# Two-layer graph network with sorted-edge aggregation and layer normalisation

A Trainium2 kernel in raw Bass, and a series of changes to it. Each change is traced through the code, then its result is given.

The Vector engine (DVE) sorts edge keys held in `K` and `KT`, with tensor-engine (PE) transposes between row and column phases, and derives index tables, segment flags and a `plan` from the sorted order. A layer-0 loop of `STEPS` = 49 steps gathers edge pairs on GPSIMD, transposes them on PE, forms segmented sums and maxima by DVE scans and means from the sums, runs a two-layer MLP and scatters the results into `node_rows`. A layer-1 loop gathers node rows, normalises them into `x1`, sums them by segment, applies a linear layer and scatters into `g_table`. The final normalisation of output tiles is interleaved into that loop where `plan` says that a tile is settled, and the remaining tiles run in a trailing loop, with the last tile directly after it. Each engine has its own instruction stream, and counted semaphores order them against each other and DVE against itself.

## The inputs

The reference program's inputs, by name, type and shape:

~~~text
x: float32 [100000, 64]
src: int32 [50000]
dst: int32 [50000]
edge_attr_32: float32 [50000, 32]
L0_gnn_u: float32 [16, 1]
L0_gnn_W1: float32 [97, 128]
L0_gnn_b1: float32 [128]
L0_gnn_W2: float32 [128, 64]
L0_gnn_b2: float32 [64]
L1_gnn_W: float32 [64, 64]
L1_gnn_b: float32 [64]
~~~

## The kernel

This version passes the check below. Parts that the changes do not touch are left out, as marked.

~~~python
from contextlib import ExitStack
import numpy as np
import concourse.bass as bass
from concourse import mybir
ALU = mybir.AluOpType
ACT = mybir.ActivationFunctionType
AX_X = mybir.AxisListType.X
F32 = mybir.dt.float32
I32 = mybir.dt.int32
P = 128
NODES, FEAT = 100000, 64
EDGES, EFEAT = 50000, 32
HID = 128
EPS = 1e-5
FLT_MAX = float(np.finfo(np.float32).max)
COLS = 512
LEVELS = 16
ROW_LEVELS = 9
EDGE_PARTS = 125
EDGE_COLS = EDGES // EDGE_PARTS
PAIR_COLS = EDGE_COLS // 2
HALF = NODES // 2
CODE0 = 30 * 256
SIGN_CODE = 65536
PAIR_BITS = 15
PAD = 2.0 ** 120
SKIP = 262144.0
TILES = COLS // P
GROUPS = 98
PER = 2
STEPS = GROUPS // PER
CHUNKS = GROUPS * TILES
STEP_CHUNKS = PER * TILES
PAIR_ROW = 2 * (EFEAT + 2)
HALF_ROW = EFEAT + 2
TROWS = 16
TILE = P * TROWS
N_PAD = STEPS * TILE
LAST = NODES - (STEPS - 1) * TILE
LAST_PARTS = LAST // TROWS
LN_ROWS = STEP_CHUNKS + TROWS
assert N_PAD >= NODES and LAST_PARTS * TROWS == LAST and GROUPS * COLS >= EDGES
NO_TILE = 64
SETTLE = 2
TILE_BITS = TILE.bit_length() - 1
assert TILE == 1 << TILE_BITS
C0_EARLY = 29
def gnn_kernel(nc, x, src, dst, edge_attr, u, W1, b1, W2, b2, W, b, out):
    edge_pairs = nc.dram_tensor("edge_pairs", (EDGES // 2, PAIR_ROW), F32, kind="Internal").ap()
    node_rows = nc.dram_tensor("node_rows", (N_PAD, 2, FEAT), F32, kind="Internal").ap()
    x1_table = nc.dram_tensor("x1_table", (N_PAD, FEAT), F32, kind="Internal").ap()
    g_table = nc.dram_tensor("g_table", (N_PAD, FEAT), F32, kind="Internal").ap()
    words = nc.dram_tensor("words", (P * COLS + 2,), F32, kind="Internal").ap()
    flags = nc.dram_tensor("flags", (3, P * COLS), F32, kind="Internal").ap()
    node_halves = node_rows.rearrange("n t f -> (n t) f")
    node_pairs = node_rows.rearrange("n t f -> n (t f)")
    with ExitStack() as ctx:
        def sb(name, shape, dt=F32):
            return ctx.enter_context(nc.sbuf_tensor(name, shape, dt))
        def ps(name, shape):
            return ctx.enter_context(nc.psum_tensor(name, shape, F32))
        def sem(name):
            return ctx.enter_context(nc.semaphore(name))
# ... lines 64 to 72 left out
        K = [sb(f"K{n}", [P, COLS]) for n in range(2)]
        KT = [sb(f"KT{n}", [P, COLS]) for n in range(2)]
# ... lines 75 to 103 left out
        carry = sb("carry", [P, 1])
        row_node = sb("row_node", [1, P], I32)
        row_tile = sb("row_tile", [1, P], I32)
        settled = sb("settled", [1, STEPS])
# ... lines 108 to 161 left out
        def carve(k):
            return spare[:, k * TROWS * FEAT:(k + 1) * TROWS * FEAT].rearrange("p (c f) -> p c f", f=FEAT)
# ... lines 164 to 168 left out
        p_feat = [ps(f"p_feat{n}", [FEAT, COLS]) for n in range(PER)]
        p_hid = [ps(f"p_hid{n}", [HID, COLS]) for n in range(PER)]
        p_rows_banks = ps("p_rows", [P, PER * COLS])
        p_rows = p_rows_banks[:].rearrange("p (n t f) -> p n t f", n=PER, f=FEAT)[:, :, 0:TILES, :]
        pool_stands, pe_stands, dve_stands = sem("pool_stands"), sem("pe_stands"), sem("dve_stands")
        sp_stands, act_stands = sem("sp_stands"), sem("act_stands")
        src_in, dst_in, attr_in = sem("src_in"), sem("dst_in"), sem("attr_in")
        weights_in = sem("weights_in")
# ... lines 177 to 217 left out
        z_in, z_free = sem("z_in"), sem("z_free")
        z_added, z_squared, zvar_ready, zstd_ready, zrstd_ready, z_done = (
            sem("z_added"), sem("z_squared"), sem("zvar_ready"), sem("zstd_ready"), sem("zrstd_ready"), sem("z_done"))
        out_done = sem("out_done")
        block = ctx.enter_context(nc.Block())
        def group_of(s, n):
            g = s * PER + n
            return bass.ds(g, 1) if not isinstance(g, int) else slice(g, g + 1)
        def tile_rows(t, parts=P):
            r = t * TILE
            return slice(r, r + parts * TROWS) if isinstance(t, int) else bass.ds(r, parts * TROWS)
        def planned(tile):
            return nc.s_assert_within(tile, 0, STEPS - 2, skip_runtime_bounds_check_because=
                                      "plan holds NO_TILE or more where the branch is not taken, else a tile before the last")
        @block.sync
        def _(sp):
# ... lines 234 to 250 left out
            def first_delta(t, n):
                sp.dma_start(node_rows[tile_rows(t), 1, :].rearrange("(p c) f -> p c f", p=P),
                             c0_tile[:]).then_inc(c0_out[n], 16)
# ... lines 254 to 263 left out
            def load_flags(target, row, s, n, ready):
                at = (s * PER + n) * COLS
                cols = slice(at, at + COLS) if isinstance(at, int) else bass.ds(at, COLS)
                sp.dma_start(target, flags[row, cols].partition_broadcast(target.shape[0])).then_inc(ready[n], 16)
            def load_idx(slot, table, s, n, ready):
                sp.dma_start(slot[n][:], table[:, group_of(s, n), :].rearrange("p a t -> p (a t)")).then_inc(ready[n], 16)
# ... lines 270 to 292 left out
                        load_flags(inverse_b[n][:], 2, s, n, flags_in)
                    rows = tile_rows(s, P)
                    if isinstance(s, int) and s == STEPS - 1:
                        rows = tile_rows(s, LAST_PARTS)
                    sp.dma_start(node_rows[rows, 0, :], x[rows, :]).then_inc(x_out[0], 16)
            sp.wait_ge(idx_kept, 1)
            l0_step(0, first=True)
            l0_step(1)
            with sp.Fori(2, STEPS - 1) as s:
                l0_step(s)
            l0_step(STEPS - 1)
            l0_step(STEPS)
            sp.dma_start(node_rows[NODES:N_PAD, 0, :], x[0:N_PAD - NODES, :]).then_inc(x_out[1], 16)
            sp.wait_ge(g_idx_ready, 1)
            sp.wait_ge(dst_kept, GROUPS)
            sp.wait_ge(x_out[0], 16 * STEPS)
            sp.wait_ge(x_out[1], 16)
            for n in range(PER):
                sp.wait_ge(scattered[n], 16 * TILES * STEPS)
            def l1_load(s):
                if not (isinstance(s, int) and s == 0):
                    sp.wait_ge(l1_gathered, s * 16 * STEP_CHUNKS)
                for n in range(PER):
                    load_idx(idx_in, dst_idx, s, n, l1_in_idx)
                if not (isinstance(s, int) and s == 0):
                    sp.wait_ge(y_ready, s)
                sp.dma_start(near[:, STEP_CHUNKS:, :, :],
                             node_rows[tile_rows(s)].rearrange("(p c) t f -> p c t f", p=P)).then_inc(tile_in, 16)
            def l1_keep(s):
                sp.wait_ge(x1_ready, (s + 1) * 2)
                sp.dma_start(x1_table[tile_rows(s), :].rearrange("(p c) f -> p c f", p=P),
                             x1[:, STEP_CHUNKS:, :]).then_inc(x1_out, 16)
            def l1_flags(s):
                for n in range(PER):
                    if not (isinstance(s, int) and s == 0):
                        sp.wait_ge(aggr_ready, (s - 1) * PER + n + 1)
                    load_flags(same_b[n][:], 0, s, n, l1_flags_in)
            def l1_out(s):
                if not (isinstance(s, int) and s == 0):
                    sp.wait_ge(l1_scattered, s * 16 * STEP_CHUNKS)
                for n in range(PER):
                    load_idx(idx_out, g_idx, s, n, l1_out_idx)
            def norm_load(t):
                sp.wait_ge(z_added, t + 1)
                sp.sem_inc(sp_stands, 1)
                sp.wait_ge(x1_out, (t + 1) * 16)
                sp.sem_inc(sp_stands, 1)
                sp.dma_start(in_x1, x1_table[tile_rows(t), :].rearrange("(p c) f -> p c f", p=P)).then_inc(z_in, 16)
                sp.dma_start(in_g, g_table[tile_rows(t), :].rearrange("(p c) f -> p c f", p=P)).then_inc(z_in, 16)
            sp.wait_ge(plan_ready, 1)
            sp.wait_ge(averaged, GROUPS)
            l1_load(0)
            l1_flags(0)
            l1_out(0)
            l1_load(1)
            l1_keep(0)
            l1_flags(1)
            l1_load(2)
            l1_keep(1)
            l1_flags(2)
            with sp.Fori(2, STEPS - 1) as s:
                tile = sp.value_load(plan[0:1, bass.ds(s, 1)], min_val=0, max_val=NO_TILE + STEPS)
                l1_load(s + 1)
                with sp.If(tile < NO_TILE):
                    norm_load(planned(tile))
                with sp.Else():
                    sp.sem_inc(sp_stands, 1)
                l1_keep(s)
                l1_flags(s + 1)
                l1_out(s - 1)
            tile = sp.value_load(plan[0:1, STEPS - 1:STEPS], min_val=0, max_val=NO_TILE + STEPS)
            with sp.If(tile < NO_TILE):
                norm_load(planned(tile))
            with sp.Else():
                sp.sem_inc(sp_stands, 1)
            l1_keep(STEPS - 1)
            l1_out(STEPS - 2)
            l1_out(STEPS - 1)
            sp.wait_ge(l1_scattered, 16 * STEP_CHUNKS * STEPS)
            sp.wait_ge(x1_out, 16 * STEPS)
            done = sp.value_load(plan[0:1, STEPS:STEPS + 1], min_val=0, max_val=STEPS - 2)
            with sp.Fori(done, STEPS - 1) as t:
                norm_load(t)
            norm_load(STEPS - 1)
        @block.gpsimd
        def _(pool):
            pool.iota(pair_i[:], pattern=[[1, PAIR_COLS], [0, 2]], base=0,
                      channel_multiplier=PAIR_COLS).then_inc(pair_iota, 1)
            pool.iota(part_i[:], pattern=[[0, 1]], base=0, channel_multiplier=1).then_inc(part_iota, 1)
            pool.memset(ident[:], 0.0).then_inc(ident_zero, 1)
            pool.wait_ge(ident_zero, 1)
            pool.affine_select(out=ident[:], in_=ident[:], compare_op=ALU.not_equal, fill=1.0, base=0,
                               pattern=[[-1, P]], channel_multiplier=1).then_inc(ident_done, 1)
            def gather(n, target, table, top, ready):
                pool.sem_inc(pool_stands, 1)
                for t in range(TILES):
                    pool.indirect_dma_start(out=target(t), out_offset=None, in_=table,
                                            in_offset=bass.IndirectOffsetOnAxis(ap=idx_in[n][:, t:t + 1], axis=0),
                                            bounds_check=top, oob_is_err=False).then_inc(ready, 16)
            def scatter(n, source, table, top, ready):
                pool.sem_inc(pool_stands, 1)
                for t in range(TILES):
                    pool.indirect_dma_start(out=table, in_=source(t), in_offset=None,
                                            out_offset=bass.IndirectOffsetOnAxis(ap=idx_out[n][:, t:t + 1], axis=0),
                                            bounds_check=top, oob_is_err=False).then_inc(ready, 16)
            def l0_gather(s, first=False):
                for n in range(PER):
                    pool.wait_ge(in_idx[n], (s + 1) * 16)
                    if not first:
                        pool.wait_ge(attrs_turned, (s - 1) * PER + n + 1)
                        pool.wait_ge(dst_kept, (s - 1) * PER + n + 1)
                    gather(n, lambda t, n=n: pairs[n][:, t, :], edge_pairs, EDGES // 2 - 1, gathered[n])
            def l0_scatter(s):
                for n in range(PER):
                    pool.wait_ge(out_idx[n], (s + 1) * 16)
                    pool.wait_ge(delta_ready, s * PER + n + 1)
                    scatter(n, lambda t, n=n: delta[n][:, t, :], node_halves, 2 * N_PAD - 1, scattered[n])
# ... lines 410 to 422 left out
            def l1_gather(s, first=False):
                if not first:
                    pool.wait_ge(y_ready, s)
                for n in range(PER):
                    pool.wait_ge(l1_in_idx[n], (s + 1) * 16)
                    gather(n, lambda t, n=n: near[:, n * TILES + t, :, :].rearrange("p t f -> p (t f)"),
                           node_pairs, N_PAD - 1, l1_gathered)
            def l1_scatter(s):
                pool.wait_ge(g_ready, s + 1)
                for n in range(PER):
                    pool.wait_ge(l1_out_idx[n], (s + 1) * 16)
                    scatter(n, lambda t, n=n: delta[n][:, t, :], g_table, N_PAD - 1, l1_scattered)
# ... lines 435 to 443 left out
        def _(act):
# ... lines 445 to 458 left out
            act.dma_start(words[0:1].rearrange("(a c) -> a c", a=1), sentinel[:]).then_inc(words_out, 16)
            act.dma_start(words[P * COLS + 1:P * COLS + 2].rearrange("(a c) -> a c", a=1), sentinel[:]).then_inc(words_out, 16)
            act.wait_ge(sort_done, 1)
            act.dma_start(words[1:P * COLS + 1].rearrange("(p c) -> p c", p=P), K[1][:]).then_inc(words_out, 16)
            act.wait_ge(words_out, 48)
            act.dma_start(prev[:], words[0:P * COLS].rearrange("(p c) -> p c", p=P)).then_inc(near_words, 16)
            act.dma_start(nxt[:], words[2:P * COLS + 2].rearrange("(p c) -> p c", p=P)).then_inc(near_words, 16)
            def keep_table(n, to):
                act.wait_ge(idx_turned, n + 1)
                turned_v = p_turn[n % 2][:].rearrange("p (t g) -> p g t", t=TILES)
                act.activation(to[:], turned_v[:, 0:GROUPS, :], ACT.Copy).then_inc(idx_kept, 1)
            keep_table(0, pair_idx)
            act.wait_ge(tables, 1)
            act.dma_start(flags[0, :].rearrange("(p c) -> p c", p=P), same[:]).then_inc(flags_out, 16)
            act.dma_start(flags[1, :].rearrange("(p c) -> p c", p=P), floor_f[:]).then_inc(flags_out, 16)
            for n, to in enumerate((row_idx, node_at, twin_at)):
                keep_table(n + 1, to)
            act.wait_ge(inverse_ready, 1)
            act.dma_start(flags[2, :].rearrange("(p c) -> p c", p=P), inverse[:]).then_inc(flags_out, 16)
            def l0_hidden(s, first=False):
                for n in range(PER):
                    act.wait_ge(hid_psum, s * PER + n + 1)
                    if not first:
                        act.wait_ge(delta_psum, (s - 1) * PER + n + 1)
                    act.activation(hidden[n][:], p_hid[n][:], ACT.Relu, bias=c1[:, 0:1]).then_inc(hid_ready, 1)
                act.dma_start(g_table[tile_rows(s), :].rearrange("(p c) f -> p c f", p=P), g0_tile[:]).then_inc(g0_out, 16)
            act.wait_ge(g0_ready, 1)
            act.wait_ge(c1_ready, 1)
            l0_hidden(0, first=True)
            with act.Fori(1, STEPS) as s:
                l0_hidden(s)
            def l1_square(s):
                act.wait_ge(yc_ready, s + 1)
                act.activation(ysq[:], yc[:], ACT.Square).then_inc(ysq_ready, 1)
            def l1_deviation(s):
                act.wait_ge(yvar_ready, s + 1)
                act.activation(ystd[:], yvar[:], ACT.Sqrt, bias=eps[:, 0:1], scale=1.0 / FEAT).then_inc(ystd_ready, 1)
            def norm_square(t):
                act.wait_ge(z_added, t + 2)
                act.activation(zsq, z, ACT.Square).then_inc(z_squared, 1)
            def norm_deviation(t):
                act.wait_ge(zvar_ready, t + 1)
                act.activation(zstd[:], zvar[:], ACT.Sqrt, bias=eps[:, 0:1], scale=1.0 / FEAT).then_inc(zstd_ready, 1)
            def norm_store(t, parts=P):
                act.wait_ge(z_done, t + 2)
                act.dma_start(out[tile_rows(t, parts), :].rearrange("(p c) f -> p c f", p=parts),
                              z_out[0:parts]).then_inc(out_done, 16)
                act.wait_ge(out_done, (t + 1) * 16)
                act.sem_inc(z_free, 1)
            l1_square(0)
            l1_deviation(0)
            l1_square(1)
            act.wait_ge(gz_ready, 1)
            act.activation(gr[:], gz[:], ACT.Relu).then_inc(gr_ready, 1)
            l1_deviation(1)
            act.wait_ge(plan_ready, 1)
            act.sem_inc(z_free, 1)
            with act.Fori(2, STEPS) as s:
                tile = act.value_load(plan[0:1, bass.ds(s, 1)], min_val=0, max_val=NO_TILE + STEPS)
                l1_square(s)
                act.wait_ge(gz_ready, s)
                act.activation(gr[:], gz[:], ACT.Relu).then_inc(gr_ready, 1)
                l1_deviation(s)
                with act.If(tile < NO_TILE):
                    tile = planned(tile)
                    norm_square(tile)
                    norm_deviation(tile)
                    norm_store(tile)
                with act.Else():
                    act.sem_inc(act_stands, 1)
            act.wait_ge(gz_ready, STEPS)
            act.activation(gr[:], gz[:], ACT.Relu).then_inc(gr_ready, 1)
            done = act.value_load(plan[0:1, STEPS:STEPS + 1], min_val=0, max_val=STEPS - 2)
            with act.Fori(done, STEPS - 1) as t:
                norm_square(t)
                norm_deviation(t)
                norm_store(t)
            norm_square(STEPS - 1)
            norm_deviation(STEPS - 1)
            norm_store(STEPS - 1, LAST_PARTS)
        @block.tensor
        def _(pe):
            pe.wait_ge(c1_relu_ready, 1)
            pe.matmul(p_rows[:, 0, 0, :], c1_relu[:], w2[:], start=True, stop=True).then_inc(c0_psum, 1)
            pe.wait_ge(ident_done, 1)
            pe.wait_ge(weights_in, 16 * 8)
            pe.transpose(p_hid[0][0:FEAT, 0:FEAT], w_in[:], ident[0:FEAT, 0:FEAT]).then_inc(w_turned, 1)
            for n in range(2 * (LEVELS - ROW_LEVELS)):
                pe.wait_ge(turn_ready, n + 1)
# ... lines 548 to 564 left out
            pe.wait_ge(counts_local, 1)
            pe.transpose(p_hid[1][0:1, 0:P], count[:, COLS - 1:COLS], ident[:])
            pe.transpose(p_hid[1][0:1, P:2 * P], whole[:], ident[:])
            pe.transpose(p_hid[1][0:1, 2 * P:3 * P], node[:, 0:1], ident[:]).then_inc(counts_turned, 1)
            pe.wait_ge(rows_counted, 1)
            pe.transpose(p_hid[1][:, 3 * P:3 * P + 1], row_counts[0:1, 0:P], ident[0:1, 0:1]).then_inc(carry_turned, 1)
            def l0_turn(s, n, first=False):
                pe.wait_ge(edge_picked, s * PER + n + 1)
                if not first:
                    pe.wait_ge(maxed, (s - 1) * PER + n + 1)
                for t in range(TILES):
                    ins = pe.transpose(p_feat[n][0:EFEAT, t * P:(t + 1) * P], pairs[n][:, t, 0:EFEAT], ident[:])
                ins.then_inc(attrs_turned, 1)
            def l0_mlp_in(s, n, first=False):
                pe.wait_ge(averaged, s * PER + n + 1)
                if not first:
                    pe.wait_ge(hid_ready, (s - 1) * PER + n + 1)
                pe.matmul(p_hid[n][:], w1[:], feats[n][:], start=True, stop=True).then_inc(hid_psum, 1)
            def l0_mlp_out(s, n, first=False):
                pe.wait_ge(hid_ready, s * PER + n + 1)
                if not first:
                    pe.wait_ge(delta_ready, (s - 1) * PER + n + 1)
                for t in range(TILES):
                    ins = pe.matmul(p_rows[:, n, t, :], hidden[n][:, t * P:(t + 1) * P], w2[:],
                                    start=True, stop=True)
                ins.then_inc(delta_psum, 1)
            def l0_pe(s, first=False):
                l0_turn(s, 0, first)
                l0_mlp_in(s, 0, first)
                l0_turn(s, 1, first)
                l0_mlp_out(s, 0, first)
                l0_mlp_in(s, 1, first)
                l0_mlp_out(s, 1, first)
# ... lines 598 to 603 left out
            def l1_pe(s, first=False):
                pe.wait_ge(x1_ready, s * 2 + 1)
                for n in range(PER):
                    if not first:
                        pe.wait_ge(aggr_ready, (s - 1) * PER + n + 1)
                    pe.sem_inc(pe_stands, 1)
                    for t in range(TILES):
                        ins = pe.transpose(p_feat[n][:, t * P:(t + 1) * P], x1[:, n * TILES + t, :], ident[:])
# ... lines 612 to 625 left out
        def _(dve):
            steps = [0]
            def link(ins):
                steps[0] += 1
                ins.then_inc(sorting, 1)
                dve.wait_ge(sorting, steps[0])
            def mark(ins):
                steps[0] += 1
                ins.then_inc(sorting, 1)
            mark(dve.memset(one[:], 1.0))
            mark(dve.memset(row_counts[:, 0:1], 0.0))
            mark(dve.memset(feats[1][:, COLS - 1:COLS], 0.0))
            mark(dve.memset(aggr[1][:, COLS - 1:COLS], 0.0))
            dve.memset(eps[:], EPS).then_inc(setup, 1)
            dve.memset(sentinel[:], PAD).then_inc(setup, 1)
# ... lines 641 to 643 left out
            link(dve.tensor_copy(src_f[q, :], src_i[q, :]))
            mark(dve.tensor_scalar(low[q, :], src_f[q, :], float(HALF), float(SIGN_CODE), ALU.is_lt, ALU.mult))
            link(dve.tensor_scalar(far[q, :], src_f[q, :], HALF - 0.5, None, ALU.subtract))
            link(dve.scalar_tensor_tensor(out=far[q, :], in0=far[q, :], scalar=-1.0, in1=far[q, :],
# ... lines 648 to 665 left out
            dve.wait_ge(w_turned, 1)
            dve.tensor_copy(w_t[:], p_hid[0][0:FEAT, 0:FEAT]).then_inc(w_t_ready, 1)
            dve.wait_ge(part_iota, 1)
            for bit in range(8):
                mark(dve.tensor_scalar(bit_a[:, bit:bit + 1], part_i[:], bit, None, ALU.logical_shift_right))
            dve.wait_ge(sorting, steps[0])
            link(dve.tensor_scalar(bit_b[:], bit_a[:], 1, None, ALU.bitwise_and))
# ... lines 673 to 675 left out
            def exchange(bufs, cur, dist, mirrored=False, ends_phase=None):
                a = bufs[cur][:].rearrange("p (a t d) -> p a t d", t=2, d=dist)
                o = bufs[1 - cur][:].rearrange("p (a t d) -> p a t d", t=2, d=dist)
                left, right = a[:, :, 0, :], a[:, :, 1, :]
                back = slice(None, None, -1) if mirrored and dist > 1 else slice(None)
                dve.tensor_tensor(o[:, :, 0, :], left, right[:, :, back], ALU.min)
                ins = dve.tensor_tensor(o[:, :, 1, :], right, left[:, :, back], ALU.max)
                if ends_phase is not None:
                    ins.then_inc(ends_phase, 1)
                else:
                    link(ins)
                return 1 - cur
            cur = 1
            for level in range(1, ROW_LEVELS + 1):
                cur = exchange(K, cur, 2 ** (level - 1), mirrored=True)
                for d in range(level - 2, -1, -1):
                    cur = exchange(K, cur, 2 ** d)
            for level in range(ROW_LEVELS + 1, LEVELS + 1):
                m = level - ROW_LEVELS - 1
                dve.tensor_scalar(K[1 - cur][:], K[cur][:], flip[:, m:m + 1], None, ALU.mult).then_inc(turn_ready, 1)
                dve.wait_ge(untangled, 2 * m + 1)
                cur = 0
                for d in range(m, -1, -1):
                    cur = exchange(KT, cur, 2 ** d, ends_phase=turn_ready if d == 0 else None)
                dve.wait_ge(untangled, 2 * m + 2)
                cur = 0
                for d in range(ROW_LEVELS - 1, -1, -1):
                    cur = exchange(K, cur, 2 ** d, ends_phase=sort_done if d == 0 and level == LEVELS else None)
            dve.wait_ge(sort_done, 1)
            here = K[1]
            link(dve.tensor_scalar(code_here[:], here[:].bitcast(I32), PAIR_BITS, None, ALU.logical_shift_right))
            link(dve.tensor_scalar(pair_bits[:], here[:].bitcast(I32), 2 ** PAIR_BITS - 1, None, ALU.bitwise_and))
            dve.tensor_copy(pair_f[:], pair_bits[:]).then_inc(pairs_known, 1)
            link(dve.tensor_scalar(lower[:], code_here[:], float(SIGN_CODE), None, ALU.is_ge))
            link(dve.scalar_tensor_tensor(out=off[:], in0=lower[:], scalar=float(-SIGN_CODE), in1=code_here[:],
                                          op0=ALU.mult, op1=ALU.add))
            link(dve.tensor_scalar(back2[:], off[:], 2.0, 1.0 - 2 * CODE0, ALU.mult, ALU.add))
            link(dve.tensor_tensor(back2[:], back2[:], lower[:], ALU.mult))
            link(dve.scalar_tensor_tensor(out=node[:], in0=off[:], scalar=float(HALF - CODE0), in1=back2[:],
                                          op0=ALU.add, op1=ALU.subtract))
            dve.wait_ge(near_words, 32)
            mark(dve.tensor_scalar(code_prev[:], prev[:].bitcast(I32), PAIR_BITS, None, ALU.logical_shift_right))
            link(dve.tensor_scalar(code_next[:], nxt[:].bitcast(I32), PAIR_BITS, None, ALU.logical_shift_right))
            mark(dve.tensor_tensor(same[:], code_here[:], code_prev[:], ALU.is_equal))
            mark(dve.tensor_tensor(ends[:], code_here[:], code_next[:], ALU.is_equal))
            link(dve.tensor_tensor(twin[:], here[:], prev[:], ALU.is_equal))
            link(dve.tensor_scalar(floor_f[:], same[:], 2.0, -1.0, ALU.mult, ALU.add))
            link(dve.tensor_scalar(floor_f[:], floor_f[:], FLT_MAX, None, ALU.mult))
            link(dve.tensor_scalar(skip[:], ends[:], SKIP, 1.0, ALU.mult, ALU.add))
            dve.scalar_tensor_tensor(out=row_f[:], in0=node[:], scalar=2.0, in1=skip[:],
                                     op0=ALU.mult, op1=ALU.add).then_inc(tables, 1)
            mark(dve.memset(settled[:], 0.0))
            mark(dve.memset(normed[:, 0:1], 0.0))
            ones = one[:, 0:1].broadcast_to([P, COLS])
            mark(dve.tensor_tensor_scan(count[:], same[:], ones, 0.0, ALU.mult, ALU.add))
            dve.tensor_reduce(whole[:], same[:], AX_X, ALU.min).then_inc(counts_local, 1)
            dve.wait_ge(counts_turned, 1)
            mark(dve.tensor_copy(row_node[:], p_hid[1][0:1, 2 * P:3 * P]))
            link(dve.tensor_copy(row_ends[:], p_hid[1][0:1, 0:2 * P]))
            dve.tensor_tensor_scan(row_counts[:, 1:P + 1], row_ends[:, P:2 * P], row_ends[:, 0:P], 0.0,
                                   ALU.mult, ALU.add).then_inc(rows_counted, 1)
            link(dve.tensor_scalar(row_tile[:], row_node[:], TILE_BITS, None, ALU.logical_shift_right))
            first_rows = slice(PER, PER * (STEPS - SETTLE), PER)
            link(dve.tensor_copy(settled[:, SETTLE + 1:STEPS], row_tile[:, first_rows]))
            link(dve.tensor_tensor_scan(normed[:, 1:STEPS + 1], one[0:1, 0:1].broadcast_to([1, STEPS]), settled[:],
                                        0.0, ALU.add, ALU.min))
            link(dve.tensor_tensor(idle[:], normed[:, 0:STEPS], normed[:, 1:STEPS + 1], ALU.is_equal))
            mark(dve.scalar_tensor_tensor(out=plan[:, 0:STEPS], in0=idle[:], scalar=float(NO_TILE), in1=normed[:, 0:STEPS],
                                          op0=ALU.mult, op1=ALU.add))
            dve.tensor_copy(plan[:, STEPS:STEPS + 1], normed[:, STEPS:STEPS + 1]).then_inc(plan_ready, 1)
            dve.wait_ge(carry_turned, 1)
            link(dve.tensor_copy(carry[:], p_hid[1][:, 3 * P:3 * P + 1]))
            link(dve.tensor_tensor_scan(count[:], same[:], ones, carry[:, 0:1], ALU.mult, ALU.add))
            dve.reciprocal(inverse[:], count[:]).then_inc(inverse_ready, 1)
            def l0_pick(s, n):
                g = s * PER + n
                at = group_of(s, n)
                dve.wait_ge(gathered[n], (s + 1) * 16 * TILES)
                dve.tensor_tensor(wrong[n][:], pairs[n][:, :, EFEAT + 1], node_at[:, at, :].rearrange("p a t -> p (a t)"),
                                  ALU.not_equal).then_inc(edge_known, 1)
                dve.wait_ge(edge_known, g + 1)
                dve.tensor_tensor(odd[n][:], wrong[n][:], twin_at[:, at, :].rearrange("p a t -> p (a t)"),
                                  ALU.max).then_inc(edge_odd, 1)
                dve.wait_ge(edge_odd, g + 1)
                dve.sem_inc(dve_stands, 1)
                dve.copy_predicated(out=pairs[n][:, :, 0:HALF_ROW], mask=odd[n][:].unsqueeze(2).broadcast_to([P, TILES, HALF_ROW]),
                                    data=pairs[n][:, :, HALF_ROW:PAIR_ROW]).then_inc(edge_picked, 1)
                dve.wait_ge(edge_picked, g + 1)
                dve.tensor_copy(dst_idx[:, at, :].rearrange("p a t -> p (a t)"), pairs[n][:, :, EFEAT]).then_inc(dst_kept, 1)
            def l0_scan(s, n, first=False):
                g = s * PER + n
                dve.wait_ge(attrs_turned, g + 1)
                dve.wait_ge(flags_in[n], (s + 1) * 48)
                if not first:
                    dve.wait_ge(hid_psum, (s - 1) * PER + n + 1)
                if not (first and n == 0):
                    dve.wait_ge(maxed, g)
                dve.tensor_tensor_scan(feats[n][0:EFEAT, :], same_b[n][0:EFEAT, :], p_feat[n][0:EFEAT, :],
                                       feats[1 - n][0:EFEAT, COLS - 1:COLS], ALU.mult, ALU.add).then_inc(summed, 1)
                dve.tensor_tensor_scan(feats[n][EFEAT:2 * EFEAT, :], floor_b[n][:], p_feat[n][0:EFEAT, :],
                                       feats[1 - n][EFEAT:2 * EFEAT, COLS - 1:COLS], ALU.min, ALU.max).then_inc(maxed, 1)
                dve.wait_ge(summed, g + 1)
                dve.tensor_tensor(feats[n][2 * EFEAT:3 * EFEAT, :], feats[n][0:EFEAT, :], inverse_b[n][:],
                                  ALU.mult).then_inc(averaged, 1)
            def l0_delta(s, n, first=False):
                dve.wait_ge(delta_psum, s * PER + n + 1)
                if not first:
                    dve.wait_ge(scattered[n], s * 16 * TILES)
                dve.tensor_tensor(delta[n][:], p_rows[:, n, :, :],
                                  b2_b[:].unsqueeze(1).broadcast_to([P, TILES, FEAT]), ALU.add).then_inc(delta_ready, 1)
            def l0_dve(s, first=False):
                for n in range(PER):
                    l0_pick(s, n)
                    l0_scan(s, n, first)
                for n in range(PER):
                    l0_delta(s, n, first)
# ... lines 792 to 797 left out
            def rows_b(a, rows=LN_ROWS):
                return a[:].unsqueeze(2).broadcast_to([P, rows, FEAT])
            def l1_norm(s):
                dve.wait_ge(l1_gathered, (s + 1) * 16 * STEP_CHUNKS)
                dve.wait_ge(tile_in, (s + 1) * 16)
                dve.tensor_tensor(y[:], near[:, :, 0, :], near[:, :, 1, :], ALU.add).then_inc(y_ready, 1)
                tile = None
                if not isinstance(s, int):
                    tile = dve.value_load(plan[0:1, bass.ds(s, 1)], min_val=0, max_val=NO_TILE + STEPS)
                dve.wait_ge(y_ready, s + 1)
                dve.tensor_reduce(ysum[:], y[:], AX_X, ALU.add).then_inc(ysum_ready, 1)
                dve.wait_ge(ysum_ready, s + 1)
                dve.tensor_scalar(ymean[:], ysum[:], inv, None, ALU.mult).then_inc(ymean_ready, 1)
                dve.wait_ge(ymean_ready, s + 1)
                dve.tensor_tensor(yc[:], y[:], rows_b(ymean), ALU.subtract).then_inc(yc_ready, 1)
                return tile
            def l1_scale(s, first=False):
                dve.wait_ge(ysq_ready, s + 1)
                dve.tensor_reduce(yvar[:], ysq[:], AX_X, ALU.add).then_inc(yvar_ready, 1)
                dve.wait_ge(ystd_ready, s + 1)
                dve.reciprocal(yrstd[:], ystd[:]).then_inc(yrstd_ready, 1)
                dve.wait_ge(yrstd_ready, s + 1)
                if not first:
                    dve.wait_ge(x1_turned, s * PER)
                    dve.wait_ge(x1_out, s * 16)
                for rows in (slice(0, STEP_CHUNKS), slice(STEP_CHUNKS, LN_ROWS)):
                    n_rows = rows.stop - rows.start
                    dve.tensor_tensor(x1[:, rows, :], yc[:, rows, :],
                                      yrstd[:, rows].unsqueeze(2).broadcast_to([P, n_rows, FEAT]), ALU.mult).then_inc(x1_ready, 1)
            def l1_sum(s, first=False):
                for n in range(PER):
                    g = s * PER + n
                    dve.wait_ge(x1_turned, g + 1)
                    dve.wait_ge(l1_flags_in[n], (s + 1) * 16)
                    if not first:
                        dve.wait_ge(g_psum, (s - 1) * PER + n + 1)
                    if not (first and n == 0):
                        dve.wait_ge(aggr_ready, g)
                    dve.tensor_tensor_scan(aggr[n][:], same_b[n][:], p_feat[n][:], aggr[1 - n][:, COLS - 1:COLS],
                                           ALU.mult, ALU.add).then_inc(aggr_ready, 1)
            def l1_bias(s):
                dve.wait_ge(g_psum, (s + 1) * PER)
                dve.tensor_tensor(gz[:].rearrange("p (n t) f -> p n t f", n=PER), p_rows,
                                  b_b[:].unsqueeze(1).unsqueeze(1).broadcast_to([P, PER, TILES, FEAT]),
                                  ALU.add).then_inc(gz_ready, 1)
            def l1_centre(s, first=False):
                dve.wait_ge(gr_ready, s + 1)
                dve.tensor_reduce(gsum[:], gr[:], AX_X, ALU.add).then_inc(gsum_ready, 1)
                dve.wait_ge(gsum_ready, s + 1)
                dve.tensor_scalar(gmean[:], gsum[:], inv, None, ALU.mult).then_inc(gmean_ready, 1)
                dve.wait_ge(gmean_ready, s + 1)
                if not first:
                    dve.wait_ge(l1_scattered, s * 16 * STEP_CHUNKS)
                for n in range(PER):
                    ins = dve.tensor_tensor(delta[n][:], gr[:, n * TILES:(n + 1) * TILES, :],
                                            gmean[:, n * TILES:(n + 1) * TILES].unsqueeze(2).broadcast_to([P, TILES, FEAT]),
                                            ALU.subtract)
                ins.then_inc(g_ready, 1)
            for n in range(PER):
                dve.wait_ge(scattered[n], 16 * TILES * STEPS)
            def norm_add(t):
                dve.wait_ge(z_done, t + 1)
                dve.sem_inc(dve_stands, 1)
                dve.wait_ge(z_in, (t + 1) * 32)
                dve.tensor_tensor(z, in_x1, in_g, ALU.add).then_inc(z_added, 1)
            def norm_scale(t):
                dve.wait_ge(z_squared, t + 1)
                dve.tensor_reduce(zvar[:], zsq, AX_X, ALU.add).then_inc(zvar_ready, 1)
                dve.wait_ge(zstd_ready, t + 1)
                dve.reciprocal(zrstd[:], zstd[:]).then_inc(zrstd_ready, 1)
                dve.wait_ge(zrstd_ready, t + 1)
                dve.wait_ge(z_free, t + 1)
                dve.tensor_tensor(z_out, z, rows_b(zrstd, TROWS), ALU.mult).then_inc(z_done, 1)
            dve.sem_inc(z_added, 1)
            dve.sem_inc(z_done, 1)
            l1_norm(0)
            l1_scale(0, first=True)
            l1_sum(0, first=True)
            l1_norm(1)
            l1_bias(0)
            l1_scale(1)
            l1_sum(1)
            l1_centre(0, first=True)
            with dve.Fori(2, STEPS) as s:
                tile = l1_norm(s)
                l1_bias(s - 1)
                with dve.If(tile < NO_TILE):
                    norm_add(planned(tile))
                with dve.Else():
                    dve.sem_inc(dve_stands, 1)
                l1_scale(s)
                l1_sum(s)
                with dve.If(tile < NO_TILE):
                    norm_scale(planned(tile))
                with dve.Else():
                    dve.sem_inc(dve_stands, 1)
                l1_centre(s - 1)
            l1_bias(STEPS - 1)
            l1_centre(STEPS - 1)
            done = dve.value_load(plan[0:1, STEPS:STEPS + 1], min_val=0, max_val=STEPS - 2)
            with dve.Fori(done, STEPS - 1) as t:
                norm_add(t)
                norm_scale(t)
            norm_add(STEPS - 1)
            norm_scale(STEPS - 1)
_INS = ["x", "src", "dst", "edge_attr_32", "L0_gnn_u", "L0_gnn_W1", "L0_gnn_b1", "L0_gnn_W2", "L0_gnn_b2", "L1_gnn_W", "L1_gnn_b"]
def kernel(**inputs):
    import numpy as _np
    import concourse.bacc as _bacc
    from concourse import mybir as _mybir
    from concourse.bass_utils import run_bass_kernel_spmd as _run
    nc = _bacc.Bacc("TRN2", target_bir_lowering=False, num_devices=1)
    arrays, args = {}, []
    for name in _INS:
        a = _np.ascontiguousarray(inputs[name])
        arrays[f"in_{name}"] = a
        args.append(nc.dram_tensor(f"in_{name}", a.shape, _mybir.dt.from_np(a.dtype), kind="ExternalInput").ap())
    args.append(nc.dram_tensor("out_0", (NODES, FEAT), F32, kind="ExternalOutput").ap())
    gnn_kernel(nc, *args)
# ... lines 917 to 919 left out
~~~

## The check

Each version is built for the chip and then run in the instruction-level simulator with its race detector on. The run must end, and the outputs must be finite and agree with the reference within bounds. A version can fail by a data race (a PSUM bank conflict among them), a semaphore race, a deadlock, NaN or inf, wrong values, a read of memory that it has not written, or a refusal by the build. The simulator fills memory that was never written with NaN and refuses most reads of bytes that still belong to an earlier tile.

## Change 1, to the kernel above

~~~diff
--- before.py
+++ after.py
@@ -334,7 +334,6 @@
                     load_idx(idx_out, g_idx, s, n, l1_out_idx)
             def norm_load(t):
                 sp.wait_ge(z_added, t + 1)
-                sp.sem_inc(sp_stands, 1)
                 sp.wait_ge(x1_out, (t + 1) * 16)
                 sp.sem_inc(sp_stands, 1)
                 sp.dma_start(in_x1, x1_table[tile_rows(t), :].rearrange("(p c) f -> p c f", p=P)).then_inc(z_in, 16)
~~~

The change removes the `sp_stands` increment that stood between the `z_added` wait and the `x1_out` wait in `norm_load`. Two things are to be checked: whether both waits, now back to back, still hold before the loads overwrite `in_x1` and `in_g`, and whether every use of `sp_stands` is independent of how often `norm_load` increments it.

`dve.sem_inc(z_added, 1)` sets the count to 1 and each `norm_add` adds 1, so `z_added` at `t + 1` means that `norm_add(t - 1)` has finished reading `in_x1` and `in_g`. Each `l1_keep` adds 16 to `x1_out`. `l1_keep(s)` needs `x1_ready` at `(s + 1) * 2`, and DVE writes `x1` in step `s` only behind `dve.wait_ge(x1_out, s * 16)`. One such DMA is in flight at a time, so `(t + 1) * 16` means that tile `t` has landed. Both counts only rise, so the first condition stays true during the second wait. The Trainium skill's DMA page says that waits happen on the issuing sequencer before dispatch. Both therefore hold ahead of the loads.

Of the 47 steps from 2 to 48, let `k` take the branch; `done` equals `k`. No printed line waits on `sp_stands`, and in layer 1 it used to rise 2k + (47 − k) + 2(48 − k) + 2 = 145 − k times, a number set by the data; now it rises 96 − k times. The tile handshake runs through `z_added`, `z_in`, `z_squared`, `z_done` and `z_free`, each raised by its own producer, so it advances without `sp_stands`.

Verdict: it passes the check.

Result: the version passed the check.

## Change 2, to the kernel above

~~~diff
--- before.py
+++ after.py
@@ -730,10 +730,10 @@
             mark(dve.tensor_tensor_scan(count[:], same[:], ones, 0.0, ALU.mult, ALU.add))
             dve.tensor_reduce(whole[:], same[:], AX_X, ALU.min).then_inc(counts_local, 1)
             dve.wait_ge(counts_turned, 1)
-            mark(dve.tensor_copy(row_node[:], p_hid[1][0:1, 2 * P:3 * P]))
             link(dve.tensor_copy(row_ends[:], p_hid[1][0:1, 0:2 * P]))
             dve.tensor_tensor_scan(row_counts[:, 1:P + 1], row_ends[:, P:2 * P], row_ends[:, 0:P], 0.0,
                                    ALU.mult, ALU.add).then_inc(rows_counted, 1)
+            link(dve.tensor_copy(row_node[:], p_hid[1][0:1, 2 * P:3 * P]))
             link(dve.tensor_scalar(row_tile[:], row_node[:], TILE_BITS, None, ALU.logical_shift_right))
             first_rows = slice(PER, PER * (STEPS - SETTLE), PER)
             link(dve.tensor_copy(settled[:, SETTLE + 1:STEPS], row_tile[:, first_rows]))
~~~

The change moves the `tensor_copy` into `row_node` from before the `row_ends` copy to after the `rows_counted` scan, and orders it with `link` instead of `mark`. Two things are to be checked: whether its read of `p_hid[1]` is kept apart from the transpose that `rows_counted` releases, and whether the `sorting` counts still order `row_ends` and `row_node` before their readers.

`p_hid[1]` holds 512 fp32 columns, 2048 bytes per partition, which is one PSUM bank. The moved copy reads columns 256 to 383 of partition 0. PE executes `pe.wait_ge(rows_counted, 1)` and then transposes into column 384 on partitions 0 to 127. The scan into `row_counts` raises `rows_counted`, and the copy now comes after that scan. Once the scan completes, PE may write while DVE performs the copy. The wait that `link` adds holds DVE only, and `dve.wait_ge(carry_turned, 1)` also holds DVE only, further down. PE waits for nothing that the copy raises.

The columns are disjoint, but the Trainium skill's PSUM page makes the unit of conflict the bank and the 32-partition quadrant, reads included. The quadrant of partitions 0 to 31 of this bank is used by both engines with no order between them.

The `sorting` counts are sound. `link` on `row_ends` waits for that copy before the scan reads it, and `link` on `row_node` waits before the shift into `row_tile`. The unordered PSUM access remains.

Verdict: it fails with a data race.

Result: the version failed with a data race.

~~~text
PsumBankConflict: PSUM bank conflict (core 0): PE WRITE(p_hid1) and the earlier DVE READ(p_hid1) both use PSUM bank 5, partitions 0-31, and nothing orders them: the earlier instruction is DVE instruction #337 and engine PE is only synchronized with DVE instructions through #336. Two engines may not access one 2048-byte PSUM bank within the same 32-partition quadrant at the same time, reads included and whether or not their bytes overlap (here partitions 0-0 on DVE and 0-127 on PE): the bank is one single-ported RAM per partition and the hardware does not arbitrate. On trn2 the NEFF runs to completion and NRT reports TRAINIUM_NC_ERROR_TYPE_PSUM_COLLISION (NRT_EXEC_COMPLETED_WITH_ERR, code 1004), a colliding read can return corrupted data and a colliding Activation or DVE write is mostly dropped; measured for every pairing of a PE write, an Activation read or write and a DVE read or write in one block, clean across quadrants and across banks. Order the two with a semaphore wait, or put them on different banks. (neuron-cc's scheduler fences such pairs, in a pass concourse does not run; Tile serializes the accesses to each PSUM bank.)
[cut]
~~~

## Change 3, to the kernel above

~~~diff
--- before.py
+++ after.py
@@ -500,7 +500,7 @@
                 act.wait_ge(zvar_ready, t + 1)
                 act.activation(zstd[:], zvar[:], ACT.Sqrt, bias=eps[:, 0:1], scale=1.0 / FEAT).then_inc(zstd_ready, 1)
             def norm_store(t, parts=P):
-                act.wait_ge(z_done, t + 2)
+                act.wait_ge(z_done, t + 1)
                 act.dma_start(out[tile_rows(t, parts), :].rearrange("(p c) f -> p c f", p=parts),
                               z_out[0:parts]).then_inc(out_done, 16)
                 act.wait_ge(out_done, (t + 1) * 16)
@@ -856,8 +856,6 @@
             for n in range(PER):
                 dve.wait_ge(scattered[n], 16 * TILES * STEPS)
             def norm_add(t):
-                dve.wait_ge(z_done, t + 1)
-                dve.sem_inc(dve_stands, 1)
                 dve.wait_ge(z_in, (t + 1) * 32)
                 dve.tensor_tensor(z, in_x1, in_g, ALU.add).then_inc(z_added, 1)
             def norm_scale(t):
@@ -869,7 +867,6 @@
                 dve.wait_ge(z_free, t + 1)
                 dve.tensor_tensor(z_out, z, rows_b(zrstd, TROWS), ALU.mult).then_inc(z_done, 1)
             dve.sem_inc(z_added, 1)
-            dve.sem_inc(z_done, 1)
             l1_norm(0)
             l1_scale(0, first=True)
             l1_sum(0, first=True)
~~~

The change drops the initial `z_done` increment, lowers the `z_done` wait in `norm_store` by one, and removes the `z_done` wait and `dve_stands` increment from `norm_add`. Two things are to be checked: whether `norm_store(t)` still waits until `norm_scale(t)` has written `z_out`, and whether `norm_add(t)` overwrites `z` only after the previous tile's `norm_scale` has finished reading it.

After the change `z_done` starts at 0 and `norm_scale` raises it on the instruction that writes `z_out`. Tiles run in ascending order, so `norm_scale(t)` brings it to `t + 1`, the value that `norm_store(t)` now awaits. The store still follows the write.

`norm_scale(t - 1)` ends with `dve.tensor_tensor(z_out, z, ...)`, which reads `z`. `norm_add(t)` overwrites `z` behind one wait, `z_in` at `(t + 1) * 32`. SP issues those loads once `z_added` reaches `t + 1` and `x1_out` reaches `(t + 1) * 16`. `norm_add(t - 1)` supplies the former and `l1_keep(t)` the latter, so neither count shows that the multiply has finished.

The first three entries of `settled` are 0, so `normed` can rise in only 46 of 49 steps and `done` is at most 46. The trailing `dve.Fori(done, STEPS - 1)` thus has at least two trips. In the second, `norm_add(done + 1)` directly follows `norm_scale(done)`, whose own `zrstd_ready` wait covers DVE only through the reciprocal. FIFO issue does not close this: the Trainium skill's VectorE page says that an op that is not held starts before earlier ones finish. The write of `z` races with that read.

Verdict: it fails with a data race.

Result: the version failed with a data race.

~~~text
RaceCondition: Single-core race (core 0)
WRITE(pair_tile) without proper synchronization with prior op READ(pair_tile) which is DVE instruction #2050, but this WRITE is only synchronized with DVE instructions through #2049.
Prior Instruction I-2291 : DVE TensorTensor wait:S[z_free]>=R[DVE_tmp_2279] out=[dt.float32@pair_tile_set+4096:[[13600, 128], [1, 1024]]] in=[dt.float32@pair_tile_set+2048:[[13600, 128], [1, 1024]], dt.float32@zrstd_set:[[16, 128], [1, 16], [0, 64]]] op=AluOpType.mult  update:S[z_done]++1
Current Instruction I-2284 : DVE TensorTensor wait:S[z_in]>=R[DVE_tmp_2281] out=[dt.float32@pair_tile_set+2048:[[13600, 128], [1, 1024]]] in=[dt.float32@pair_tile_set:[[13600, 128], [1, 1024]], dt.float32@pair_tile_set+1024:[[13600, 128], [1, 1024]]] op=AluOpType.add  update:S[z_added]++1
~~~

## Change 4, on top of change 1

~~~diff
--- before.py
+++ after.py
@@ -335,7 +335,6 @@
             def norm_load(t):
                 sp.wait_ge(z_added, t + 1)
                 sp.wait_ge(x1_out, (t + 1) * 16)
-                sp.sem_inc(sp_stands, 1)
                 sp.dma_start(in_x1, x1_table[tile_rows(t), :].rearrange("(p c) f -> p c f", p=P)).then_inc(z_in, 16)
                 sp.dma_start(in_g, g_table[tile_rows(t), :].rearrange("(p c) f -> p c f", p=P)).then_inc(z_in, 16)
             sp.wait_ge(plan_ready, 1)
~~~

The change removes the remaining `sp_stands` increment from `norm_load`, so the `z_added` and `x1_out` waits lead straight into the load of `in_x1`. Two things are to be checked: whether the build accepts two waits directly ahead of that `dma_start` and enforces both, and whether nothing needs `sp_stands` to advance when the branch taken is `norm_load` rather than `sp.Else()`.

SP already runs `sp.wait_ge(plan_ready, 1)` and `sp.wait_ge(averaged, GROUPS)` straight into `l1_load(0)`, whose first instruction is a `dma_start`. Runtime thresholds in consecutive waits occur in `l1_scale`, with `x1_turned` at `s * PER` and `x1_out` at `s * 16` before a `tensor_tensor`. The build takes both forms. The removed `sem_inc` raised a count and held nothing; the Trainium skill's DMA page places waits on the issuing sequencer before dispatch. `z_added` at `t + 1` shows that `norm_add(t - 1)` has read the input tiles, and `x1_out` at `(t + 1) * 16` that tile `t` is stored.

With `k` branches taken in 47 steps, `sp_stands` rose 96 − k times in layer 1 in the version it starts from and now rises there 47 − k times, in `sp.Else()` only. No printed line waits on it. In the taken branch, `norm_add(t)` needs `z_in` at `(t + 1) * 32`, which the two loads give as 2 × 16 per tile. SP cannot block itself: three zero entries of `settled` keep `t` at most `s - 3`, so `l1_keep(t)` is already issued, and `norm_add(t - 1)` uses loads already issued. Every wait on this path is met.

Verdict: it passes the check.

Result: the version passed the check.
